# A change to a kernel

A Trainium2 kernel in raw Bass. Each change is traced through the code before it is run; then its result is given, and at the end why.

## The inputs

From the reference program:

~~~python
kernel_name = 'mk_adaln_ffn_d2_seqx_r4_2459a0'
~~~

The reference program's inputs, by name, type and shape:

~~~text
x: float32 [2, 1024, 256]
itok_Sx32_0_1023: int32 [1024, 32]
condB_uprev: float32 [2]
itok_B_0_15: int32 [2]
mask_SxS_bk0: bool [1024, 1024]
mask_Sx32_bk1: bool [1024, 32]
L0_cond_Wq: float32 [256, 256]
L0_cond_bq: float32 [256]
L0_cond_Wk: float32 [256, 256]
L0_cond_bk: float32 [256]
L0_cond_Wv: float32 [256, 256]
L0_cond_bv: float32 [256]
L0_cond_Wo: float32 [256, 256]
L0_cond_bo: float32 [256]
L0_ffn_w1: float32 [256, 1024]
L0_ffn_b1: float32 [1024]
L0_ffn_w2: float32 [1024, 256]
L0_ffn_b2: float32 [256]
L1_cond_fc1_w: float32 [1024, 256]
L1_cond_fc1_b: float32 [1024]
L1_cond_fc2_w: float32 [192, 1024]
L1_cond_fc2_b: float32 [192]
L1_cond_experts_w: float32 [16, 64, 1024]
L1_cond_experts_b: float32 [16, 64]
L1_ffn_router_w: float32 [8, 256]
L1_ffn_expert_weights: float32 [8, 256, 256]
~~~

## The kernel

This version passes the check below. Parts that the changes do not touch are left out, as marked.

~~~python
import concourse.bass as bass
from concourse import mybir
from contextlib import ExitStack
import numpy as np
F32 = mybir.dt.float32
F32R = mybir.dt.float32r
F16 = mybir.dt.float16
BF16 = mybir.dt.bfloat16
I32 = mybir.dt.int32
U8 = mybir.dt.uint8
U32 = mybir.dt.uint32
ALU = mybir.AluOpType
ACT = mybir.ActivationFunctionType
AX = mybir.AxisListType
P = 128
B, S, D, H = 2, 1024, 256, 16
DH = D // H
K_SPARSE = 32
N = B * S
KD = D // P
WIDTH = 1024
KW = WIDTH // P
SHARED = 192
PART = D - SHARED
NE = 8
HG = 4
GROUPS = H // HG
AUG = 64
QB = 4
VW = 32
VC = DH + 1
FEW_KEYS = 256
LAMBDA_MAX, ALPHA = 10.0, 5.0
SCALE = 1.0 / 4.0
BIG = 1.0e30
FMAX = 3.0e38
QC = 512
CHUNKS = N // QC
UNITS = B * GROUPS
JOBS = 8
OF_POOL = (3, 8, 13, 18, 23, 28)
OF_ACT = (1, 6, 11, 16, 21, 26)
NUMBER = {"_pool": len(OF_POOL), "_act": len(OF_ACT), "_dve": K_SPARSE - len(OF_POOL) - len(OF_ACT)}
POOL_WEIGHS = (4,)
AHEAD_AT = (1, 1, 4, 6)
LAG = 12
C_ID, C_HM, C_E8, C_END = 0, 128, 136, 144
class Shape:
    def __init__(self, keys):
        self.T = keys
        self.NT = keys // P
        self.SQ = 2048 * P // keys
        self.NQ = self.SQ // P
        self.NC = S // self.SQ
        self.NBK = keys // 256
        self.CP = min(512, self.SQ)
        self.NB = 2 if keys <= 256 else 1
        self.LEAD = 4 if self.NB == 2 else 0
        self.SPLIT = 6 if self.NB == 2 else 0
        self.TP = min(self.NT, 4)
        self.QP = min(self.NQ, 4)
        self.PROJECTED = B * self.NT + B * S // P
        self.EVERY = K_SPARSE * self.NQ // self.PROJECTED
def bass_adaln_ffn(nc, io, out, general_only=False, fast_only=False):
    ctx = ExitStack()
    with ctx:
        def sb(name, shape, dt, at=ctx):
            return at.enter_context(nc.sbuf_tensor(name, shape, dt))
        def sem(name):
            return ctx.enter_context(nc.semaphore(name))
        cst = sb("cst", [P, C_END], F32)
        ident, headmask, iota8 = cst[:, C_ID:C_ID + P], cst[:, C_HM:C_HM + 8], cst[:, C_E8:C_E8 + 8]
        attT = sb("attT", [P, KD, N], F32)
        cols = sb("cols", [P, 20], F32)
        cbias = sb("cbias", [P, B, KD], F32)
        small = sb("small", [1, 8], I32)
        flags = sb("flags", [P, 4], F32)
        few = sb("few", [1, 4], I32)
        psG = ctx.enter_context(nc.psum_tensor("psG", [P, 2, 512], F32))
        psS = ctx.enter_context(nc.psum_tensor("psS", [P, 2, 512], F32))
        psO = ctx.enter_context(nc.psum_tensor("psO", [P, 2, 512], F32))
        psM = ctx.enter_context(nc.psum_tensor("psM", [P, 2, 512], F32))
        RING = [psG[:, 0, :], psG[:, 1, :], psS[:, 0, :], psS[:, 1, :]]
        actx = ExitStack()
        shapes = [Shape(1024)] if general_only else [Shape(256)] if fast_only else [Shape(256), Shape(1024)]
        Qn = sb("Qn", [P, B, S // P, D], F32, actx)
        Mneg = sb("Mneg", [P, 2048], BF16, actx)
        iota16 = sb("iota16", [P, 1024], F16, actx)
        idm = sb("idm", [P, S // P, K_SPARSE // 4], I32, actx)
        idx1 = sb("idx1", [P, S // P, K_SPARSE], F32, actx)
        ident16 = sb("ident16", [P, P], F16, actx)
        identm = sb("identm", [P, B, P], BF16, actx)
        lam = sb("lam", [P, 6, B], F32, actx)
        Pr = sb("Pr", [P, 2 * HG, 1024], F32, actx)
        xT = Pr[:, 0:4, :].rearrange("p (k a) n -> p k (a n)", k=KD)
        wqkv = Pr[:, 4:6, 0:3 * D]
        bqkv = Pr[:, 6, 0:3 * D]
        W = sb("W", [P, 2048], F32, actx)
        ramp = W[:, 0:1024]
        idx = W[:, 1024:1280].bitcast(I32).rearrange("p (q k) -> p q k", k=K_SPARSE)
        idmf = W[:, 1280:1536].rearrange("p (q k) -> p q k", k=K_SPARSE)
        shift = sb("shift", [P, QB, HG], F32, actx)
        shiftb = sb("shiftb", [P, HG, 4], F32, actx)
        Qa = sb("Qa", [P, QB, HG, AUG], F32R, actx)
        Ka = sb("Ka", [P, 2, HG, AUG], F32R, actx)
        L = {k: sem("ld_" + k) for k in ("cst", "x", "wqkv", "idx", "u", "small", "cols", "mask")}
        s = {k: sem(k) for k in ("consts_ready", "idx_ready", "lam_exp", "cleared", "self_setup", "greatest", "greatest_full",
                                 "flag_ready", "attention_done")}
        ATTENTION_SEMS = (
            "self_dve", "self_pool", "self_act", "zeroed", "zeroed_keys", "proj_full", "proj_out", "kv_out",
            "cnt_out", "cntT_full", "cntT_out", "bias_exp", "w_ready", "qg_full", "qg_out",
            "kt_full", "kt_out", "kg_ready", "ka_ready", "ka_full", "kp_out", "qa_split",
            "qa_shift", "qa_full", "qat_out", "g_scores", "g_max", "s_scores", "s_exp",
            "s_prob", "s_prob_pool", "maskT_out", "qa_copied",
            "pv_done", "ot_out", "on_full", "on_out", "recip", "at_full",
            "at_out", "shift_hi", "shift_ready", "eq_ready_dve", "eq_used_dve", "eq_ready_pool", "eq_used_pool",
            "eq_ready_act", "eq_used_act")
        def setup_pool(pool):
            nc.gpsimd.memset(Qa[:, :, :, :].bitcast(F32), 0.0).then_inc(s["cleared"], 1)
            nc.gpsimd.memset(Ka[:, :, :, :].bitcast(F32), 0.0).then_inc(s["cleared"], 1)
            pool.wait_ge(s["cleared"], 2)
            nc.gpsimd.memset(Ka[:, :, :, 48:50].bitcast(F32), 1.0).then_inc(s["cleared"], 1)
        def setup_dve(dve):
            dve.wait_ge(L["cst"], 32)
            nc.vector.tensor_copy(iota16[:, :], ramp).then_inc(s["consts_ready"], 1)
            nc.vector.tensor_copy(ident16[:, :], ident).then_inc(s["consts_ready"], 1)
            dve.wait_ge(L["idx"], 32)
            nc.vector.tensor_copy(idmf, idm[:, :, :].bitcast(U8)).then_inc(s["self_setup"], 1)
            nc.vector.tensor_copy(idx1[:, :, :], idx).then_inc(s["self_setup"], 1)
            dve.wait_ge(s["self_setup"], 2)
            nc.vector.scalar_tensor_tensor(idx1[:, :, :], idx1[:, :, :], 1.0, idmf,
                                           ALU.add, ALU.mult).then_inc(s["idx_ready"], 1)
            dve.wait_ge(s["lam_exp"], 1)
            nc.vector.tensor_scalar(lam[:, 1, :], lam[:, 1, :], LAMBDA_MAX, None, ALU.mult).then_inc(s["self_setup"], 1)
            dve.wait_ge(s["self_setup"], 3)
            nc.vector.tensor_scalar(lam[:, 2, :], lam[:, 1, :], 1.0, None, ALU.is_ge).then_inc(s["self_setup"], 1)
            nc.vector.tensor_scalar(lam[:, 3, :], lam[:, 1, :], 1.0, None, ALU.min).then_inc(s["self_setup"], 1)
            nc.vector.tensor_scalar(lam[:, 4, :], lam[:, 1, :], 1.0, -1.0, ALU.min, ALU.mult).then_inc(s["self_setup"], 1)
            dve.wait_ge(s["self_setup"], 6)
            nc.vector.tensor_scalar(lam[:, 5, :], lam[:, 2, :], -1.0, 1.0, ALU.mult, ALU.add).then_inc(s["self_setup"], 1)
            for b in range(B):
                nc.vector.tensor_scalar(identm[:, b, :], ident, lam[:, 2, b:b + 1], None,
                                        ALU.mult).then_inc(s["consts_ready"], 1)
            dve.wait_ge(s["self_setup"], 7)
            dve.wait_ge(s["idx_ready"], 1)
            nc.vector.tensor_reduce(flags[:, 0:1], idx1[:, :, :], AX.XY, ALU.max).then_inc(s["greatest"], 1)
            dve.wait_ge(s["greatest_full"], 1)
            nc.vector.tensor_reduce(flags[0:1, 1:2], psM[0:1, 0, 0:P], AX.X, ALU.max).then_inc(s["self_setup"], 1)
            dve.wait_ge(s["self_setup"], 8)
            nc.vector.scalar_tensor_tensor(flags[0:1, 2:3], flags[0:1, 1:2], float(FEW_KEYS), lam[0:1, 2, 0:1],
                                           ALU.is_le, ALU.mult).then_inc(s["self_setup"], 1)
            dve.wait_ge(s["self_setup"], 9)
            nc.vector.tensor_tensor(few[0:1, 0:1], flags[0:1, 2:3], lam[0:1, 2, 1:2],
                                    ALU.mult).then_inc(s["flag_ready"], 1)
        def setup_tensor(pe):
            pe.wait_ge(s["greatest"], 1)
            pe.wait_ge(L["cst"], 32)
            nc.tensor.transpose(psM[0:1, 0, 0:P], flags[:, 0:1], ident).then_inc(s["greatest_full"], 1)
        def either(eng, run):
            if len(atts) == 1:
                run(atts[0])
                return
            eng.wait_ge(s["flag_ready"], 1)
            flag = eng.value_load(few[0:1, 0:1], min_val=0, max_val=1)
            with eng.If(flag == 1):
                run(atts[0])
            with eng.Else():
                run(atts[1])
        def setup_act(act):
            act.wait_ge(L["u"], 16)
            nc.scalar.activation(lam[:, 1, :], lam[:, 0, :], ACT.Exp, scale=-ALPHA).then_inc(s["lam_exp"], 1)
        class Attention:
            def __init__(self, sh, tag, at):
                self.sh = sh
                self.s = {k: sem(k + tag) for k in ATTENTION_SEMS}
                self.nd = self.np = self.na = 0
                self.Kn = sb("Kn" + tag, [P, B, sh.NT, D], F32, at)
                self.VA = sb("VA" + tag, [P, B, sh.NT, H * VC], F32, at)
                self.QG = sb("QG" + tag, [P, 2, sh.SQ], F32R, at)
                self.KT = sb("KT" + tag, [P, sh.T], F32, at)
                if sh.NB == 1:
                    self.compared(tag)
                self.KG = sb("KG" + tag, [P, sh.NB, HG, sh.T], F32R, at)
                self.KP = sb("KP" + tag, [P, sh.NB, HG, sh.T], F32R, at)
                if sh.NB == 2:
                    self.compared(tag)
                self.QAT = sb("QAT" + tag, [P, 2, 2, sh.SQ], F32R, at)
                self.OTs = sb("OTs" + tag, [P, sh.SQ], F32, at)
                self.An = sb("An" + tag, [P, sh.NQ, P], F32, at)
                self.rden = sb("rden" + tag, [P, sh.NQ, HG], F32, at)
                self.Cn = sb("Cn" + tag, [P, sh.T], F32, at)
                self.dense = sh.T == S
                self.pool_weighs = () if self.dense else POOL_WEIGHS
                if self.pool_weighs:
                    self.MnegT = sb("MnegT" + tag, [P, 1024], BF16, at)
                if self.dense:
                    self.CT = sb("CT" + tag, [P, 2048], BF16, at)
                    self.maskT = sb("maskT" + tag, [P, 512], I32, at)
                else:
                    self.CT = W
            def compared(self, tag):
                sh = self.sh
                self.RINGS = {"_dve": 12, "_pool": 6, "_act": 6} if sh.NB == 2 else {"_dve": 3, "_pool": 2, "_act": 2}
                self.NA = 2 if sh.NB == 2 else 1
                with ExitStack() as place:
                    self.EQ = {who: sb("EQ" + who + tag, [P, n, sh.T], F16, place) for who, n in self.RINGS.items()}
                    self.apart = sb("apart" + tag, [P, self.NA, sh.T], F16, place)
            def lister(self, k):
                return "_pool" if k in OF_POOL else "_act" if k in OF_ACT else "_dve"
            def counting(self, c):
                tiles = range(c * self.sh.NQ, (c + 1) * self.sh.NQ)
                behind = not self.dense
                for m in tiles:
                    for k in range(K_SPARSE):
                        yield "entry", m, k
                        if behind and m > tiles[0] and k == 8:
                            yield "counts", m - 1, 0
                        if behind and m > tiles[0] and k == 16:
                            yield "turn_counts", m - 1, 0
                        if behind and m > tiles[0] and k == 28:
                            yield "turned_counts", m - 1, 0
                    if not behind or m == tiles[-1]:
                        yield "counts", m, 0
                        yield "turn_counts", m, 0
                        yield "turned_counts", m, 0
            def bank_of_counts(self, m):
                if self.dense:
                    return psO[:, :, :].rearrange("p a b -> p (a b)")
                return psO[:, m % 2, 0:self.sh.T]
            def compare(self, eng, who, m, k, op):
                mine = [j for j in range(K_SPARSE) if self.lister(j) == who]
                e, n = m * len(mine) + mine.index(k), self.RINGS[who]
                if e == 0:
                    eng.wait_ge(s["consts_ready"], 1)
                    eng.wait_ge(s["idx_ready"], 1)
                if self.dense and m % self.sh.NQ == 0 and k == mine[0] and m:
                    eng.wait_ge(self.s["g_scores"], 2 * JOBS * UNITS * (m // self.sh.NQ))
                if e >= n:
                    eng.wait_ge(self.s["eq_used" + who], e - n + 1)
                op(self.EQ[who][:, e % n, :], idx1[:, m, k:k + 1]).then_inc(self.s["eq_ready" + who], 1)
            def compare_on(self, eng, nceng, who, m, k):
                self.compare(eng, who, m, k, lambda eq, one: nceng.tensor_scalar(
                    eq, iota16[:, 0:self.sh.T], one, None, ALU.is_equal))
            def compare_act(self, act, m, k):
                def op(eq, one):
                    apart = self.apart[:, self.na % self.NA, :]
                    if self.na >= self.NA:
                        act.wait_ge(self.s["eq_ready_act"], self.na - self.NA + 1)
                    self.na += 1
                    nc.scalar.activation(apart, iota16[:, 0:self.sh.T], ACT.Abs, bias=one,
                                         scale=-1.0).then_inc(self.s["self_act"], 1)
                    act.wait_ge(self.s["self_act"], self.na)
                    return nc.scalar.activation(eq, apart, ACT.Relu, bias=1.0, scale=-1.0)
                self.compare(act, "_act", m, k, op)
            def query_tile(self, c, m, b, g):
                q = Qn[:, b, c * self.sh.NQ + m % self.sh.NQ, g * HG * DH:(g + 1) * HG * DH]
                return q.rearrange("p (h d) -> p h d", d=DH), Qa[:, m % QB, :, :]
            def wait_weighed(self, eng, n):
                by_pool = sum(j % JOBS in self.pool_weighs for j in range(n))
                eng.wait_ge(self.s["s_prob"], n - by_pool)
                if by_pool:
                    eng.wait_ge(self.s["s_prob_pool"], by_pool)
            def due(self, c):
                sh = self.sh
                n_jobs = UNITS * JOBS
                for t in range(-sh.LEAD, n_jobs + LAG + 20):
                    n = t - LAG
                    if (t + sh.LEAD) % JOBS == 0 and 0 <= (t + sh.LEAD) // JOBS < UNITS:
                        yield "guard_keys", (t + sh.LEAD) // JOBS
                    if (n + sh.SPLIT) % JOBS == 0 and 0 <= (n + sh.SPLIT) // JOBS < UNITS:
                        yield "split_keys", (n + sh.SPLIT) // JOBS
                    for tt in range(sh.NT):
                        ahead = n + sh.LEAD - (tt if sh.NB == 2 else 0)
                        if ahead % JOBS == 0 and 0 <= ahead // JOBS < UNITS:
                            yield "score_keys", ahead // JOBS * sh.NT + tt
                    if 0 <= n < n_jobs:
                        yield "score", n
                    if 0 <= t < n_jobs:
                        yield "guard", t
                    if 1 <= n <= n_jobs:
                        yield "weigh", n - 1
                    if t >= 3 and (t - 2) % sh.NBK == 0 and (t - 2) // sh.NBK - 1 < n_jobs // sh.NBK:
                        yield "query_rows", (t - 2) // sh.NBK - 1
                    for half in range(2):
                        after = n - 6 - half
                        if after >= 0 and after % HG == 0 and after // HG < 2 * UNITS:
                            yield f"values{half}", after // HG
                    if n >= 11 and (n - 11) % JOBS == 0 and (n - 11) // JOBS < UNITS:
                        yield "take", (n - 11) // JOBS
                    if n >= 13 and (n - 13) % JOBS == 0 and (n - 13) // JOBS < UNITS:
                        yield "norm", (n - 13) // JOBS
                    if n >= 23 and (n - 23) % (2 * JOBS) == 0 and (n - 23) // (2 * JOBS) < UNITS // 2:
                        yield "turn", (n - 23) // (2 * JOBS)
                    if not self.dense and t == n_jobs - 4:
                        yield "first_input", 0
                    for j, after in enumerate(AHEAD_AT):
                        if not self.dense and n - n_jobs == after:
                            yield "ahead", j
            def pool(self, pool):
                sh = self.sh
                for c in range(sh.NC):
                    for m in range(c * sh.NQ, (c + 1) * sh.NQ):
                        for k in OF_POOL:
                            self.compare_on(pool, nc.gpsimd, "_pool", m, k)
                    if c == 0:
                        nc.gpsimd.memset(self.KP[:, :, :, :].bitcast(F32), 0.0).then_inc(self.s["zeroed_keys"], 1)
                    pool.wait_ge(self.s["kv_out"], B * sh.NT)
                    if self.dense:
                        pool.wait_ge(self.s["cnt_out"], 2 * (c + 1) * sh.NQ)
                    for what, i in self.due(c):
                        if what == "guard" and not self.dense and i % JOBS == 6 and i // JOBS < len(EARLY):
                            split_lo(nc.gpsimd, pool, EARLY[i // JOBS:i // JOBS + 1])
                        if what == "first_input":
                            attention_lo(pool, 0)
                        if what == "guard_keys":
                            g = i % GROUPS
                            ug = c * UNITS + i
                            pool.wait_ge(self.s["kt_out"], (ug // 2 + 1) * (sh.NT // sh.TP))
                            if ug >= sh.NB and not (self.dense and i == 0):
                                pool.wait_ge(self.s["g_scores"], 2 * JOBS * (ug - sh.NB + 1))
                            hm = headmask[:, HG * (g % 2):HG * (g % 2) + HG]
                            nc.gpsimd.tensor_tensor(
                                self.KG[:, ug % sh.NB, :, :],
                                self.KT[:, None, :].to_broadcast([P, HG, sh.T]),
                                hm[:, :, None].to_broadcast([P, HG, sh.T]), ALU.mult).then_inc(self.s["kg_ready"], 1)
                        if what == "split_keys":
                            b, g = divmod(i, GROUPS)
                            ug = c * UNITS + i
                            for tt in range(sh.NT):
                                m = ug * sh.NT + tt
                                if m >= 2:
                                    pool.wait_ge(self.s["ka_full"], m - 1)
                                k = self.Kn[:, b, tt, g * HG * DH:(g + 1) * HG * DH].rearrange("p (h d) -> p h d", d=DH)
                                ka = Ka[:, m % 2, :, :]
                                nc.gpsimd.tensor_copy(ka[:, :, 0:16], k).then_inc(self.s["self_pool"], 1)
                                nc.gpsimd.tensor_copy(ka[:, :, 32:48], k)
                                self.np += 1
                                pool.wait_ge(self.s["self_pool"], self.np)
                                nc.gpsimd.tensor_tensor(ka[:, :, 16:32], k, ka[:, :, 0:16].bitcast(F32),
                                                        ALU.subtract).then_inc(self.s["ka_ready"], 1)
                        if what == "weigh" and i % JOBS in self.pool_weighs:
                            n = c * UNITS * JOBS + i
                            pool.wait_ge(self.s["cntT_out"], sh.NQ * (sh.NT // sh.TP))
                            pool.wait_ge(self.s["s_exp"], 2 * (n + 1))
                            pr = Pr[:, n % JOBS, :]
                            nc.gpsimd.tensor_tensor(pr, pr, W[:, 1024:2048], ALU.mult).then_inc(self.s["s_prob_pool"], 1)
                        if what == "guard" and i % sh.NBK == 0:
                            u = i // JOBS
                            b, g = divmod(u, GROUPS)
                            m = c * UNITS * sh.NQ + i // sh.NBK
                            pool.wait_ge(self.s["qa_copied"], m + 1)
                            q, qa = self.query_tile(c, m, b, g)
                            nc.gpsimd.tensor_tensor(qa[:, :, 32:48], q, qa[:, :, 0:16].bitcast(F32),
                                                    ALU.subtract).then_inc(self.s["qa_split"], 1)
                        if what == "guard" and i % sh.NBK == sh.NBK - 1:
                            m = c * UNITS * sh.NQ + i // sh.NBK
                            qa = Qa[:, m % QB, :, :]
                            if sh.NBK > 1:
                                pool.wait_ge(self.s["shift_ready"], m + 1)
                            else:
                                pool.wait_ge(self.s["g_max"], 2 * (m + 1))
                            nc.gpsimd.tensor_copy(qa[:, :, 48], shift[:, m % QB, :]).then_inc(self.s["shift_hi"], 1)
                            pool.wait_ge(self.s["shift_hi"], m + 1)
                            nc.gpsimd.tensor_tensor(qa[:, :, 49], shift[:, m % QB, :], qa[:, :, 48].bitcast(F32),
                                                    ALU.subtract).then_inc(self.s["qa_shift"], 1)
            def tensor(self, pe):
                sh = self.sh
                log = []
                def misc(kind, n):
                    if len(log) >= 2:
                        pe.wait_ge(self.s[log[-2][0]], log[-2][1] + 1)
                    log.append((kind, n))
                    return psM[:, len(log) % 2, :]
                pe.wait_ge(L["cst"], 32)
                def project(n):
                    if n >= 4:
                        pe.wait_ge(self.s["proj_out"], n - 3)
                    if n < B * sh.NT:
                        b, tt = divmod(n, sh.NT)
                        w0, w1 = D, 3 * D
                    else:
                        b, tt = divmod(n - B * sh.NT, S // P)
                        w0, w1 = 0, D
                    for kk in range(KD):
                        mm = nc.tensor.matmul(RING[n % 4][:, 0:w1 - w0], xT[:, kk, b * S + tt * P:b * S + tt * P + P],
                                              wqkv[:, kk, w0:w1], start=(kk == 0), stop=(kk == KD - 1))
                    mm.then_inc(self.s["proj_full"], 1)
                pe.wait_ge(s["consts_ready"], 2 + B)
                pe.wait_ge(self.s["zeroed"], 2)
                for c in range(sh.NC):
                    u0 = c * UNITS
                    if c:
                        pe.wait_ge(self.s["ot_out"], u0)
                    for what, m, k in self.counting(c):
                        if what == "entry":
                            k0 = m * K_SPARSE + k
                            if c == 0 and k0 % sh.EVERY == sh.EVERY - 1 and k0 // sh.EVERY < sh.PROJECTED:
                                if k0 == sh.EVERY - 1:
                                    pe.wait_ge(L["x"], 16)
                                    pe.wait_ge(L["wqkv"], 32)
                                project(k0 // sh.EVERY)
                            banks = 1 if self.dense else 2
                            if k == 0 and m >= banks:
                                pe.wait_ge(self.s["cnt_out"], 2 * (m - banks + 1))
                            who = self.lister(k)
                            e = m * NUMBER[who] + sum(self.lister(j) == who for j in range(k))
                            pe.wait_ge(self.s["eq_ready" + who], e + 1)
                            eq = self.EQ[who][:, e % self.RINGS[who], :]
                            for f in range(0, sh.T, 512):
                                w = min(512, sh.T)
                                mm = nc.tensor.matmul(self.bank_of_counts(m)[:, f:f + w], ident16[:, :], eq[:, f:f + w],
                                                      start=(k == 0), stop=(k == K_SPARSE - 1))
                            mm.then_inc(self.s["eq_used" + who], 1)
                        if what == "turn_counts":
                            pe.wait_ge(self.s["cnt_out"], 2 * (m + 1))
                            for t4 in range(0, sh.NT, sh.TP):
                                ps = misc("cntT_out", m * (sh.NT // sh.TP) + t4 // sh.TP)
                                for j in range(sh.TP):
                                    mm = nc.tensor.transpose(ps[:, j * P:j * P + P],
                                                             self.Cn[:, (t4 + j) * P:(t4 + j + 1) * P], ident)
# ... lines 421 to 539 left out
                def misc():
                    nonlocal mi
                    mi += 1
                    return psM[:, mi % 2, :]
# ... lines 544 to 787 left out
            def __init__(self, name, shape, at=ctx):
                self.hi = sb(name + "_hi", [P] + shape, F32R, at)
                self.lo = sb(name + "_lo", [P] + shape, F32R, at)
        cT = Split("cT", [KD, QC])
        aoT = Split("aoT", [KD, QC])
        V = sb("V", [P, 3, QC], F32)
# ... lines 794 to 817 left out
        def flat(w, n0, n):
            out = []
            for part in (w.hi, w.lo):
                a = part[:]
                if len(a.shape) == 3:
                    a = a.rearrange("p a b -> p (a b)")
                elif len(a.shape) == 4:
                    a = a.rearrange("p a b c -> p (a b c)")
                out.append(a[:, n0:n0 + n])
            return out
# ... lines 828 to 839 left out
        LD = {k: sem(k) for k in ("ld_stage0", "ld_stage1", "w_hi", "w_lo0", "w_lo1", "ld_rw", "ld_residual")}
# ... lines 841 to 859 left out
        def split_hi(act, which):
            for i in which:
                act.wait_ge(LD[f"ld_stage{i % 2}"], load_values[i])
                hi = pieces[i][1][0]
                nc.scalar.copy(hi, staged[:, i % 2, 0:hi.shape[1]]).then_inc(LD["w_hi"], 1)
        def split_lo(engine, eng, which):
            for i in which:
                eng.wait_ge(LD["w_hi"], i + 1)
                hi, lo = pieces[i][1]
                engine.tensor_tensor(lo, staged[:, i % 2, 0:hi.shape[1]], hi.bitcast(F32),
                                     ALU.subtract).then_inc(LD[f"w_lo{i % 2}"], 1)
        EARLY, LATE = range(len(early)), range(len(early), len(pieces))
# ... lines 872 to 874 left out
        TT = QC // P
        ABANK = RING
        VBANK = [psO[:, 0, :], psO[:, 1, :], psM[:, 0, :], psM[:, 1, :]]
        bo, b1, b2, f1b = cols[:, 0:2], cols[:, 2:10], cols[:, 10:12], cols[:, 12:20]
        def dense_jobs():
            n = {"act": 0, "dve": 0}
            def jobs_of(stage, c, which, eng):
                for i in which:
                    yield stage, c, i, eng, n[eng]
                    n[eng] += 1
            yield from jobs_of("ao", 0, range(KD), "act")
            behind = TT * 5 - 4
            for c in range(CHUNKS + 1):
                if c < CHUNKS:
# ... lines 889 to 893 left out
                if c:
                    yield from jobs_of("experts", c - 1, range(behind), "dve")
                if c < CHUNKS:
                    yield from jobs_of("y", c, range(KD), "dve")
                now = TT * 5 if c + 1 < CHUNKS or c == CHUNKS else behind + 2
                if c:
                    yield from jobs_of("experts", c - 1, range(behind, now), "dve")
                if c == 0:
                    yield from jobs_of("ao", 1, range(1), "act")
# ... lines 903 to 915 left out
        def mm3(ps, w, a, start, stop):
            nc.tensor.matmul(ps, w[0], a[1], start=start, stop=False)
            nc.tensor.matmul(ps, w[1], a[0], start=False, stop=False)
            return nc.tensor.matmul(ps, w[0], a[0], start=False, stop=stop)
        def parts(t, *at):
            return t.hi[at], t.lo[at]
        ALL = slice(None)
        def dense_tensor(pe, part):
            def bank(e, n):
                if n >= 4:
                    pe.wait_ge(d["a_out" if e == "act" else "v_out"], n - 3)
                return (ABANK if e == "act" else VBANK)[n % 4]
            whole = set()
            def weights(name):
                if name not in whole:
                    whole.add(name)
                    for st in range(2):
                        pe.wait_ge(LD[f"w_lo{st}"], (ready_at[name] + 1 - st) // 2)
# ... lines 934 to 981 left out
        LATE_AT = (("h", 2), ("h", 5), ("y", 0), ("y", 0), ("gelu", 1), ("gelu", 4), ("c", 0))
        def late_at(stage, c, i):
            return [LATE[k] for k, at in enumerate(LATE_AT) if c == 0 and at == (stage, i)]
        def attention_hi(act, c):
            if c >= 2:
                act.wait_ge(d["v_full"], number["experts", c - 2, TT * 5 - 1] + 1)
            nc.scalar.copy(cT.hi[:, :, :], attT[:, :, c * QC:(c + 1) * QC]).then_inc(d["at_hi"], 1)
# ... lines 989 to 1019 left out
        def attention_lo(pool, c):
            pool.wait_ge(d["at_hi"], c + 1)
            nc.gpsimd.tensor_tensor(cT.lo[:, :, :], attT[:, :, c * QC:(c + 1) * QC], cT.hi[:, :, :].bitcast(F32),
                                    ALU.subtract).then_inc(d["at_lo"], 1)
        def dense_pool(pool):
            pool.wait_ge(s["attention_done"], 1)
            split_lo(nc.gpsimd, pool, [i for i, at in zip(LATE, LATE_AT) if i % 2 == 0 and at[0] in ("h", "y")])
            attention_lo(pool, 1)
            split_lo(nc.gpsimd, pool, [i for i, at in zip(LATE, LATE_AT) if i % 2 == 0 and at[0] in ("gelu", "c")])
            for c in range(2, CHUNKS):
                attention_lo(pool, c)
        def dense_vector(dve, part, links):
            nd = [links]
            def link(ins):
                nd[0] += 1
                ins.then_inc(d["self_dense"], 1)
            def settle():
                dve.wait_ge(d["self_dense"], nd[0])
            def split(tile, v, at):
                link(nc.vector.tensor_copy(tile.hi[at], v))
                settle()
                nc.vector.tensor_tensor(tile.lo[at], v, tile.hi[at].bitcast(F32), ALU.subtract).then_inc(d["parts"], 1)
# ... lines 1042 to 1162 left out
            def loads(att):
                if not att.dense:
                    load_pieces(sp, EARLY, eid)
                    return
                for c in range(att.sh.NC):
                    if c:
                        sp.wait_ge(att.s["bias_exp"], B * c)
                    sp.dma_start(att.maskT[:, :].rearrange("p (t q) -> p t q", q=att.sh.SQ // 4),
                                 io["maskT"][:, :, c * att.sh.SQ // 4:(c + 1) * att.sh.SQ // 4]).then_inc(L["mask"], 16)
                sp.wait_ge(s["attention_done"], 1)
                load_pieces(sp, EARLY, eid)
# ... lines 1174 to 1192 left out
        def _(pool):
            setup_pool(pool)
            def work(att):
                att.pool(pool)
                if att.dense:
                    pool.wait_ge(s["attention_done"], 1)
                    attention_lo(pool, 0)
                    split_lo(nc.gpsimd, pool, EARLY)
            either(pool, work)
            dense_pool(pool)
        @block.tensor
        def _(pe):
            setup_tensor(pe)
            def work(att):
                att.tensor(pe)
                pe.wait_ge(s["attention_done"], 1)
                if att.dense:
                    dense_tensor(pe, jobs[0:len(AHEAD_AT)])
            either(pe, work)
            dense_tensor(pe, jobs[len(AHEAD_AT):])
# ... lines 1213 to 1215 left out
            def work(att):
                att.act(act)
                if att.dense:
                    act.wait_ge(s["attention_done"], 1)
                    attention_hi(act, 0)
                    split_hi(act, EARLY)
                    act.wait_ge(L["cols"], 16)
                    dense_act(act, jobs[0:len(AHEAD_AT)])
# ... lines 1224 to 1229 left out
            def work(att):
                att.vector(dve)
                dve.wait_ge(s["attention_done"], 1)
                if att.dense:
                    for i in range(KD):
                        dense_vector(dve, jobs[i:i + 1], i)
# ... lines 1236 to 1243 left out
_OUT = "out_dram"
def _consts():
    c = np.zeros((P, C_END), np.float32)
    p = np.arange(P)
    c[:, C_ID:C_ID + P] = np.eye(P, dtype=np.float32)
    c[:, C_HM:C_HM + 8] = (p[:, None] // DH == np.arange(8)[None, :])
    c[:, C_E8:C_E8 + 8] = np.arange(8)
    return c
def kernel(x, itok_Sx32_0_1023, condB_uprev, itok_B_0_15, mask_SxS_bk0, mask_Sx32_bk1, L0_cond_Wq, L0_cond_bq,
# ... lines 1253 to 1257 left out
    def rows(a):
        a = np.asarray(a)
        return np.ascontiguousarray(a.reshape(a.shape[0] // P, P, -1).transpose(1, 0, 2))
    def spread(*vs):
        return np.ascontiguousarray(np.broadcast_to(np.concatenate([np.asarray(v) for v in vs])[None, :],
                                                    (P, sum(v.shape[0] for v in vs))))
    def column(v):
        return np.asarray(v).reshape(-1, P).T
    A = np.asarray
# ... lines 1267 to 1294 left out
    io = {k: nc.dram_tensor(k + "_dram", v.shape, mybir.dt.from_np(v.dtype), kind="ExternalInput").ap()
          for k, v in arrays.items()}
    out = nc.dram_tensor(_OUT, (N, D), F32, kind="ExternalOutput").ap()
# ... lines 1298 to 1300 left out
OPTIONS = dict()
~~~

## The check

Each version is built for the chip and then run in the instruction-level simulator with its race detector on. The run must end, and the outputs must be finite and agree with the reference within bounds. A version can fail by a data race, a semaphore race, a deadlock, NaN or inf, wrong values, a read of memory that it has not written, or a refusal by the build. The simulator fills memory that was never written with NaN and refuses most reads of bytes that still belong to an earlier tile.

## Change 1, to the kernel above

~~~diff
--- before.py
+++ after.py
@@ -38,7 +38,7 @@
 CHUNKS = N // QC
 UNITS = B * GROUPS
 JOBS = 8
-OF_POOL = (3, 8, 13, 18, 23, 28)
+OF_POOL = (3, 9, 15, 21, 27)
 OF_ACT = (1, 6, 11, 16, 21, 26)
 NUMBER = {"_pool": len(OF_POOL), "_act": len(OF_ACT), "_dve": K_SPARSE - len(OF_POOL) - len(OF_ACT)}
 POOL_WEIGHS = (4,)
@@ -217,7 +217,7 @@
                             yield "counts", m - 1, 0
                         if behind and m > tiles[0] and k == 16:
                             yield "turn_counts", m - 1, 0
-                        if behind and m > tiles[0] and k == 28:
+                        if behind and m > tiles[0] and k == 22:
                             yield "turned_counts", m - 1, 0
                     if not behind or m == tiles[-1]:
                         yield "counts", m, 0
~~~

### Trace

1. Hunks, in order.
- Hunk 1: `OF_POOL` goes from six entries to (3, 9, 15, 21, 27). It feeds `lister`, `NUMBER`, `compare`, the pool loop, the `EQ` rings and the semaphores `eq_ready*`/`eq_used*`.
- Hunk 2: `turned_counts` for tile m-1 is yielded at k == 22 instead of 28. It touches the placement of the reader of psM after `turn_counts` (semaphores `cntT_full`, `cntT_out`).

2. Hunk 1, membership. `OF_ACT = (1, 6, 11, 16, 21, 26)` is unchanged, and 21 is now in both tuples. `lister` tests `"_pool" if k in OF_POOL` first, so entry 21 belongs to pool. By `lister` the true counts per tile are pool 5, act 5 (1, 6, 11, 16, 26), dve 32 - 10 = 22. `NUMBER` says pool 5, act 6, dve 32 - 5 - 6 = 21. Act and dve disagree with `lister`.

3. Do producer and consumer use the same number? The producer `compare` uses `e = m * len(mine) + mine.index(k)` with `mine` from `lister`, so strides are 22 and 5. The consumer `tensor` uses `e = m * NUMBER[who] + sum(self.lister(j) == who ...)`, so strides are 21 and 6. Tile 0 agrees; from m=1 the two differ. Pool has stride 5 on both sides, `for k in OF_POOL` walks the same five, and its ring is consistent.

4. DVE ring in the 256-key shape: 12 slots, NQ = 8, NC = 1. After tile 0 PE has raised `eq_used_dve` to 22. At m=1, k=0 PE takes e=21, waits `eq_ready_dve` >= 22 (met by tile 0) and reads slot 21 % 12 = 9, which is the last entry of tile 0 again. The true entry for m=1, k=0 is e=22 in slot 10. This is PE's 23rd read.

5. Who overwrites slot 9? DVE entry e=33, under `eng.wait_ge(self.s["eq_used" + who], e - n + 1)` = 33 - 12 + 1 = 22. The value 22 is reached by the 22nd read, in tile 0; the 23rd read is of slot 9 and is not covered. If DVE has filled its ring, e=33 is released exactly as PE goes on to that read. In general at m=1, read 23+j uses slot (21+j) % 12, and the write of e=33+j waits only for 22+j uses. At a middle tile, m=3, the lag is three reads; at m=7 it is seven. Unseen DVE work (`vector`, `projected`) could order a few of these pairs through other PE semaphores, but one such link does not cover each following entry. A read and a write of the same `EQ_dve` bytes are left unordered.

6. Act ring, 6 slots, if act produces by `lister`. PE at tile m, index j waits for 6m + j + 1. It has then used 5m + j, so act can finish at most e = 5m + j + 5, a count of 5m + j + 6. The need exceeds this when m > 5: at m=6, j=0 PE wants 37 while act can reach 36 at most. That wait never ends. Even without the ring, the last tile asks for 47 and only 40 entries exist. By the ring limit alone tiles 1 to 5 pass those waits, so the race of step 5 is met earlier.

7. Does act walk `lister` or `OF_ACT`? The body of `act` is left out. If it iterates `OF_ACT`, `mine.index(21)` raises ValueError while the kernel is traced, because `mine` lacks 21. The printed lines do not decide this; DVE has no tuple of its own, which suggests a `lister` filter over `counting`.

8. Hunk 2. PE does nothing in the printed `tensor` lines at `counts`; `turn_counts` stays at k == 16, and 22 is still after it. The consumer merely comes six entries earlier on its engine; PE issues its transposes for tile m-1 before k=17 of tile m, needing `cnt_out`, whose producer comes at k == 8. No cycle arises from the printed order.

9. Weighing. The overlap at 21 makes `NUMBER` disagree with `lister`, and no printed line repairs it, so a pass is very unlikely. Under `lister` iteration the unordered reuse of `EQ_dve` slots begins in tile 1 and, by the ring limit alone, the act hang in tile 6; under tuple iteration the trace itself would fail. The forecast is a data race on the DVE comparison ring, with the hang and the build error as alternatives.

Verdict before the run: it fails with a data race (chance of passing: 2 in 100).

### Result

The version failed with a data race.

~~~text
RaceCondition: Single-core race (core 0)
WRITE(EQ_dve_256) without proper synchronization with prior op READ(EQ_dve_256) which is PE instruction #44, but this WRITE is only synchronized with PE instructions through #42.
Prior Instruction I-2807 :  PE Matmult wait:S[eq_ready_dve_256]>=24 out=[dt.float32@psO_set+512:[[1024, 128], [1, 256]]] in=[dt.float16@EQ_dve_256_set+2816:[[3072, 128], [1, 256]], dt.float16@ident16_set:[[128, 128], [1, 128]]] start_tensor_calc=False stop_tensor_calc=False tile_size=(128, 128) tile_position=(0, 0)  update:S[eq_used_dve_256]++1
Current Instruction I-19262 : DVE TensorScalarPtr wait:S[eq_used_dve_256]>=24 out=[dt.float16@EQ_dve_256_set+2816:[[3072, 128], [1, 256]]] in=[dt.float16@iota16_set:[[1024, 128], [1, 256]], dt.float32@idx1_set+52:[[256, 128], [1, 1]]] op0=AluOpType.is_equal reverse0=False op1=AluOpType.bypass reverse1=False apply_transpose=False is_tensor_scalar_addr=False is_scalar_tensor_tensor=False is_tensor_tensor_scan=False negate_second_output=False  update:S[eq_ready_dve_256]++1
~~~

## Trying a fix

Steps 2 to 5 found this with j = 2: `EQ_dve_256` offset 2816 is slot 11. PE's wait for 24 means e = 23, its 25th read; DVE's write e = 35 waits for only 24 uses. Entry 21 must leave one tuple; 22 in `OF_ACT` keeps pool's new five.

~~~diff
--- before.py
+++ after.py
@@ -40,5 +40,5 @@
 JOBS = 8
 OF_POOL = (3, 9, 15, 21, 27)
-OF_ACT = (1, 6, 11, 16, 21, 26)
+OF_ACT = (1, 6, 11, 16, 22, 26)
 NUMBER = {"_pool": len(OF_POOL), "_act": len(OF_ACT), "_dve": K_SPARSE - len(OF_POOL) - len(OF_ACT)}
 POOL_WEIGHS = (4,)
~~~

The tuples are now disjoint, so `lister` and `NUMBER` both give pool 5, act 6 and dve 21, and ring slots and semaphore counts agree in every tile and shape. Ring sizes and memory stay as they were. The remaining risk is left-out code that depends on `turned_counts` at k == 22 or on entry positions; the printed order shows no cycle there, since `turn_counts` still comes at 16. A pass is likely. Chance of passing: 90 in 100.

The patched version passed the check.

The run confirms that with disjoint tuples both hunks together pass; the patched version was not run on a chip. It cures the fault and gives up no part of the change, only moving act's entry 21 to 22. "Entry 21 must leave one tuple" is too strong: `NUMBER` counted through `lister` would also agree, and is the place to guard against a later overlap. Hunk 2 alone is not proven.

## Why change 1 failed

The deciding rule is in the code: the ring wait in `compare` counts uses, so it protects a slot only if producer and consumer number the entries alike. In the kernel before the change the tuples were disjoint, so 6 + 6 + 20 = 32 and the strides agreed.

A chip would be harmed: the Trainium skill's architecture page says engines synchronise only through semaphores, so the slot may change under the read. Even without that overlap, tile 1 would count a tile 0 entry again.

The trace in hindsight. Steps 2 to 5 decided it, and they hold, as do act's 37 against 36 and 47 against 40 in step 6.

Step 5 began at e=33, while the message shows the pair two entries later. Counting one setup transpose, 37 entries and three two-matmul projections makes k=4 of tile 1 PE #44, and the third projection's end #42. So a `proj_full` wait in the left-out DVE code likely ordered the first two pairs, as step 5 allowed.

The program was built, so step 7's ValueError is ruled out. The act hang was not reached in the failing run; in the patched version `NUMBER` and `lister` both give act 6, and the run ended. The patched version keeps k == 22 and passed, which agrees with step 8.

To carry over. When a change edits index tuples that share work among engines, look for an index in more than one of them, and check that every per-tile count derived from their lengths equals what the selecting function really hands out, on both the producer and the consumer side of the ring.
